# Causal row maximum in one masked reduction per tile, and the exact feed-forward as one straight pass over all token blocks with a tile-by-tile tail

A Trainium2 kernel in raw Bass, reviewed for correctness before it was run.

## The reference

~~~python
import numpy as np
import jax
import jax.numpy as jnp
def _softmax(x, axis=-1):
    return jax.nn.softmax(x, axis=axis)
def _gelu(x):
    return jax.nn.gelu(x, approximate=True)
def _silu(x):
    return jax.nn.silu(x)
def _sigmoid(x):
    return jax.nn.sigmoid(x)
def _layernorm(x, axis=-1, eps=1e-05):
    m = jnp.mean(x, axis=axis, keepdims=True)
    v = jnp.var(x, axis=axis, keepdims=True)
    return (x - m) / jnp.sqrt(v + eps)
def _scatter_add(tgt, idx, src, axis=0):
    return tgt.at[idx].add(src)
def _segment_sum(src, seg, n):
    return jax.ops.segment_sum(src, seg, n)
kernel_name = 'mk_seq_postln_d1_jaxref_r4_a786d5'
def setup_inputs(seed: int=0):
    np.random.seed(seed)
    _w = jnp.asarray
    def _L0_attn_setup():
        import jax, jax.numpy as jnp
        import numpy as np
        B, N, E, H = (2, 512, 256, 16)
        D = E // H
        LN_EPS = 1e-05
        key = jax.random.key(seed)
        k1, k2 = jax.random.split(key)
        x = jax.random.normal(k1, (B, N, E), dtype=jnp.float32)
        gamma = jnp.ones((E,), dtype=jnp.float32)
        beta = jnp.zeros((E,), dtype=jnp.float32)
        w_qkv = jax.random.normal(k2, (3 * E, E), dtype=jnp.float32) * E ** (-0.5)
        return {'x': x, 'gamma': gamma, 'beta': beta, 'w_qkv': w_qkv}
    _L0_attn_in = _L0_attn_setup()
    def _L0_ffn_setup():
        import jax, jax.numpy as jnp
        import numpy as np
        D_IN, D_HID = (256, 1024)
        def _ternary(key, shape):
            return jax.random.randint(key, shape, -1, 2).astype(jnp.float32)
        def _tlin(x, w, s):
            return jnp.einsum('bsi,oi->bso', x, w) * s
        key = jax.random.key(seed)
        ks = jax.random.split(key, 12)
        inv = lambda fan: 1.0 / np.sqrt(fan).astype(np.float32)
        return {'x': jax.random.normal(ks[0], (4, 512, D_IN), dtype=jnp.float32), 'w1_w': _ternary(ks[1], (D_HID, D_IN)), 'w1_s': jax.random.uniform(ks[2], (D_HID,), dtype=jnp.float32) * inv(D_IN), 'w2_w': _ternary(ks[3], (D_HID, D_IN)), 'w2_s': jax.random.uniform(ks[4], (D_HID,), dtype=jnp.float32) * inv(D_IN), 'h1_w': _ternary(ks[5], (D_HID, D_HID)), 'h1_s': jax.random.uniform(ks[6], (D_HID,), dtype=jnp.float32) * inv(D_HID), 'h2_w': _ternary(ks[7], (D_HID, D_HID)), 'h2_s': jax.random.uniform(ks[8], (D_HID,), dtype=jnp.float32) * inv(D_HID), 'w3_w': _ternary(ks[9], (D_IN, D_HID)), 'w3_s': jax.random.uniform(ks[10], (D_IN,), dtype=jnp.float32) * inv(D_HID)}
    _L0_ffn_in = _L0_ffn_setup()
    _d = {'L0_attn_x': _L0_attn_in['x'], 'L0_attn_gamma': _L0_attn_in['gamma'], 'L0_attn_beta': _L0_attn_in['beta'], 'L0_attn_w_qkv': _L0_attn_in['w_qkv'], 'L0_ffn_w1_w': _L0_ffn_in['w1_w'], 'L0_ffn_w1_s': _L0_ffn_in['w1_s'], 'L0_ffn_w2_w': _L0_ffn_in['w2_w'], 'L0_ffn_w2_s': _L0_ffn_in['w2_s'], 'L0_ffn_h1_w': _L0_ffn_in['h1_w'], 'L0_ffn_h1_s': _L0_ffn_in['h1_s'], 'L0_ffn_h2_w': _L0_ffn_in['h2_w'], 'L0_ffn_h2_s': _L0_ffn_in['h2_s'], 'L0_ffn_w3_w': _L0_ffn_in['w3_w'], 'L0_ffn_w3_s': _L0_ffn_in['w3_s']}
    _x0 = _d['L0_attn_x']
    _d['L0_attn_x'] = jax.random.normal(jax.random.fold_in(jax.random.key(seed), 1), (1, 4096, 256), dtype=_x0.dtype)
    del _x0
    return _d
def reference(L0_attn_x, L0_attn_gamma, L0_attn_beta, L0_attn_w_qkv, L0_ffn_w1_w, L0_ffn_w1_s, L0_ffn_w2_w, L0_ffn_w2_s, L0_ffn_h1_w, L0_ffn_h1_s, L0_ffn_h2_w, L0_ffn_h2_s, L0_ffn_w3_w, L0_ffn_w3_s):
    def _L0_attn_ref(x, gamma, beta, w_qkv):
        import jax, jax.numpy as jnp
        import numpy as np
        B, N, E, H = (2, 512, 256, 16)
        D = E // H
        LN_EPS = 1e-05
        b, n, e = x.shape
        h, d = (H, E // H)
        mu = jnp.mean(x, axis=-1, keepdims=True)
        var = jnp.mean(jnp.square(x - mu), axis=-1, keepdims=True)
        xn = (x - mu) * jax.lax.rsqrt(var + LN_EPS) * gamma + beta
        qkv = jnp.einsum('bne,fe->bnf', xn, w_qkv)
        q, k, v = jnp.split(qkv, 3, axis=-1)
        def to_heads(t):
            return t.reshape(b, n, h, d).transpose(0, 2, 1, 3)
        q = to_heads(q) * d ** (-0.5)
        k = to_heads(k)
        v = to_heads(v)
        sim = jnp.einsum('bhqd,bhkd->bhqk', q, k)
        causal_mask = jnp.triu(jnp.ones((n, n), dtype=bool), k=1)
        neg = -jnp.finfo(sim.dtype).max
        sim = jnp.where(causal_mask, neg, sim)
        attn = jax.nn.softmax(sim, axis=-1)
        out = jnp.einsum('bhqk,bhkd->bhqd', attn, v)
        return out.transpose(0, 2, 1, 3).reshape(b, n, h * d)
    def _L0_ffn_ref(x, w1_w, w1_s, w2_w, w2_s, h1_w, h1_s, h2_w, h2_s, w3_w, w3_s):
        import jax, jax.numpy as jnp
        import numpy as np
        D_IN, D_HID = (256, 1024)
        def _ternary(key, shape):
            return jax.random.randint(key, shape, -1, 2).astype(jnp.float32)
        def _tlin(x, w, s):
            return jnp.einsum('bsi,oi->bso', x, w) * s
        h = jax.nn.silu(_tlin(x, w1_w, w1_s)) * _tlin(x, w2_w, w2_s)
        h = jax.nn.gelu(_tlin(h, h1_w, h1_s), approximate=False)
        h = jax.nn.gelu(_tlin(h, h2_w, h2_s), approximate=False)
        return _tlin(h, w3_w, w3_s)
    x = L0_attn_x
    x = _layernorm(x + _L0_attn_ref(x, L0_attn_gamma, L0_attn_beta, L0_attn_w_qkv), axis=-1)
    x = _layernorm(x + _L0_ffn_ref(x, L0_ffn_w1_w, L0_ffn_w1_s, L0_ffn_w2_w, L0_ffn_w2_s, L0_ffn_h1_w, L0_ffn_h1_s, L0_ffn_h2_w, L0_ffn_h2_s, L0_ffn_w3_w, L0_ffn_w3_s), axis=-1)
    return x
_drawn_inputs = setup_inputs
def setup_inputs(seed=0):
    import zlib
    import numpy as np
    out = dict(_drawn_inputs(seed))
    spreads = {'L0_attn_gamma': (1.0, 0.2), 'L0_attn_beta': (0.0, 0.1)}
    factors = {'L0_ffn_w1_w': 8.0,
     'L0_ffn_w1_s': 8.0,
     'L0_ffn_w2_w': 8.0,
     'L0_ffn_w2_s': 8.0,
     'L0_ffn_h1_w': 8.0,
     'L0_ffn_h1_s': 8.0,
     'L0_ffn_h2_w': 8.0,
     'L0_ffn_h2_s': 8.0,
     'L0_ffn_w3_w': 8.0,
     'L0_ffn_w3_s': 8.0}
    for name, (base, spread) in spreads.items():
        noise = np.random.default_rng([zlib.crc32(name.encode()), seed]).standard_normal(out[name].shape)
        drawn = base * np.exp(spread * noise) if base else spread * noise
        out[name] = jnp.asarray(drawn.astype(out[name].dtype))
    for name, factor in factors.items():
        out[name] = (out[name] * factor).astype(out[name].dtype)
    return out
~~~

## The kernel before

This version passed the check below.

Parts that the change does not touch are left out, as marked.

~~~python
import concourse.bass as bass
from concourse import mybir
from contextlib import ExitStack
fp32 = mybir.dt.float32
fp32r = mybir.dt.float32r
int32 = mybir.dt.int32
ALU = mybir.AluOpType
ACT = mybir.ActivationFunctionType
AX = mybir.AxisListType
S, E, H, FF = 4096, 256, 16, 1024
D = E // H
P = 128
EC, FC = E // P, FF // P
QB = 512
NJ = S // QB
TI = QB // P
G, GH = 4, 4
GE = GH * D
NB = G * NJ
VH = 2 * GH
NU = G // 2 * NJ
LOW_BITS = 12
WC = 2048
EPS = 1e-5
MASK = -1e30
VW = D + 1
HALF = P // 2
NK, NKA = 12, 8
NQ, NQA = 6, 2
NV = 9
NM = 2
NX = 6
NPB = 3
NRING = 7
MAX_AHEAD = 3
STACK_AHEAD = 8.0
INTRO_QK = 3
def tiles_of(B):
    return TI * (B % NJ + 1)
START = [sum(tiles_of(b) for b in range(B)) for B in range(NB + 1)]
STEPS = [(B, t) for B in range(NB) for t in range(tiles_of(B))]
# ... lines 42 to 151 left out
PLAN = Schedule()
def block_kernel(nc, x, gamma, beta, wqk, wv, w1, s1, w2, s2, h1w, h1s, h2w, h2s, w3, s3, out):
    with ExitStack() as ctx:
        def sb(name, shape, dt=fp32):
            return ctx.enter_context(nc.sbuf_tensor(name, shape, dt))
# ... lines 157 to 159 left out
        KB = sb("KB", [P, NK - NKA, 2, QB], fp32r)
        QX = sb("QX", [P, NQ - NQA, 2, QB], fp32r)
# ... lines 162 to 164 left out
        early_load = [ctx.enter_context(nc.semaphore(f"early_load{n}")) for n in range(3)]
        low_bits = sb("low_bits", [1, 1], int32)
        banks = [ctx.enter_context(nc.psum_tensor(f"bank{i}", [P, 512], fp32)) for i in range(8)]
# ... lines 168 to 174 left out
        with nc.Else():
            nc.all_engine_barrier()
            feed_forward(nc, w1, s1, w2, s2, h1w, h1s, h2w, h2s, w3, s3, out, xres, ident, eps, banks)
def clear(nc, sems):
    for s in sems:
        nc.gpsimd.sem_clear(s)
    nc.all_engine_barrier()
def attend(nc, x, gamma, beta, wqk, wv, xres, ident, eps, KB, QX, banks, ff_weights, low_bits, early):
    with ExitStack() as ctx:
        def sem(name):
            return ctx.enter_context(nc.semaphore(name))
        def sb(name, shape, dt=fp32):
            return ctx.enter_context(nc.sbuf_tensor(name, shape, dt))
        xnT = sb("xnT", [P, EC, S])
        KA = sb("KA", [P, NKA, 2, QB], fp32r)
        QA = sb("QA", [P, NQA, 2, QB], fp32r)
        MR = sb("MR", [P, NM, QB], fp32r)
        ones = sb("ones", [P, 2, P], fp32r)
        V = sb("V", [P, NV * TI, VH, VW])
        PR = sb("PR", [P, NPB, GH, QB])
        wg = sb("wg", [P, 2, EC, 2 * GE])
        wvg = sb("wvg", [P, G // 2, EC, 2 * GE])
        qk_hi = sb("qk_hi", [P, QB], fp32r)
        qk_lo = sb("qk_lo", [P, QB], fp32r)
        qk_sb = sb("qk_sb", [P, QB])
        acc_sb = sb("acc_sb", [P, QB])
        pm = sb("pm", [P, 2, TI, 2, 2, NJ + 1])
        rowmax = sb("rowmax", [P, NX, TI, 2, 2])
        mneg = sb("mneg", [P, TI, P], fp32r)
        below = sb("below", [P, P])
        masked = sb("masked", [P, 2, 2, P])
        sums = sb("sums", [P, TI, GH, VW])
        recip = sb("recip", [P, TI, GH, 1])
        qscale = sb("qscale", [P, 1])
        picked = sb("picked", [P, 2])
        gb = sb("gb", [P, 2, EC])
        stats = sb("stats", [P, TI, 6])
        mv = sb("mv", [P, NJ, TI, 2])
        std = sb("std", [P, NJ, TI, 1])
        rstd = sb("rstd", [P, NJ, TI, 1])
        low_part = sb("low_part", [P, 1])
        low_max = sb("low_max", [P, 1], int32)
        xn = PR[:, NPB - 1, :, :].rearrange("p h q -> p (h q)").rearrange("p (s i e) -> p s i e", s=2, i=TI)
        chunks = [xnT[:, 0, WC * slot:WC * (slot + 1)].bitcast(int32) for slot in range(2)]
        low_row = masked[0:1, 0, 0, :]
        ored = xnT[:, 1, 0:WC].bitcast(int32)
        ACC = banks[NRING]
        const_load = sem("const_load")
        wg_load = [sem(f"wg_load{g}") for g in range(G)]
        x_load = [sem(f"x_load{c}") for c in range(NJ)]
        zeroed = sem("zeroed")
        consts = sem("consts")
        picked_done = sem("picked_done")
        ones_done = sem("ones_done")
# ... lines 229 to 265 left out
            n = B % NK
            return KA[:, n, :, :] if n < NKA else KB[:, n - NKA, :, :]
        def q_slot(B):
            n = B % NQ
            return QA[:, n, :, :] if n < NQA else QX[:, n - NQA, :, :]
        def rows(a):
            return slice(HALF * a, HALF * (a + 1))
        def chunk_block(B, c):
            return B - B % NJ + c
        def own_before(B, i, p):
            if i > 0:
                return B, maxima_of(B).index((i - 1, B % NJ, p))
            return (B - 1, maxima_of(B - 1).index((TI - 1, (B - 1) % NJ, p))) if B > 0 else None
        def v_tile(B, t):
            return TI * (v_unit(chunk_block(B, t // TI)) % NV) + t % TI
        def ring_bank(*use):
            return banks[PLAN.bank[use]]
        def st_count(s, h):
            return GH * s + h + 1
        def mx_count(B, n, a):
            return 2 * PLAN.index[B, n] + a + 1
        def stack_count(B):
            return 8 * 16 * (B + 1)
        CUTS = [0]
# ... lines 290 to 299 left out
        def _(sp):
            def stack(B):
# ... lines 302 to 311 left out
                for a in range(2):
                    fill(B, a, qk_lo, (1, 3), (2, 3), lo_stacked)
            def fill(B, a, part, q_rows, k_rows, done):
                for to, at, stacked_rows in ((q_slot(B), 0, q_rows), (k_slot(B), GE, k_rows)):
                    for r in stacked_rows:
# ... lines 317 to 351 left out
            sp.wait_ge(or_done, n_chunks + 2)
            sp.dma_start(low_row[:, :], low_part[:, :]).then_inc(row_load, 16)
            sp.wait_ge(hi_stacked, stack_count(NB - 1))
            sp.wait_ge(lo_stacked, stack_count(NB - 1))
            for g in range(2, G):
                sp.wait_ge(wg_load[g], 16)
        @block.gpsimd
        def _(pool):
            pool.memset(ident[:, :], 0.0).then_inc(zeroed, 1)
            pool.memset(below[:, :], 0.0).then_inc(zeroed, 1)
            pool.memset(qscale[:, :], float(D) ** -0.5).then_inc(zeroed, 1)
            pool.memset(eps[:, :], EPS).then_inc(consts, 1)
            pool.wait_ge(zeroed, 3)
            pool.affine_select(out=ident[:, :], in_=ident[:, :], compare_op=ALU.not_equal, fill=1.0, base=0,
                               pattern=[[-1, P]], channel_multiplier=1).then_inc(consts, 1)
            pool.affine_select(out=below[:, :], in_=below[:, :], compare_op=ALU.is_ge, fill=MASK, base=0,
                               pattern=[[-1, P]], channel_multiplier=1).then_inc(consts, 1)
            pool.affine_select(out=qscale[:, :], in_=qscale[:, :], compare_op=ALU.is_gt, fill=1.0, base=GE,
                               pattern=[[0, 1]], channel_multiplier=-1).then_inc(consts, 1)
            pool.memset(V[:, :, :, D:VW], 1.0).then_inc(consts, 1)
            pool.memset(mneg[:, :, :].bitcast(fp32), 0.0).then_inc(consts, 1)
            pool.memset(pm[:, :, 0, :, :, 1:2], -3.0e38).then_inc(consts, 1)
            def split(B):
                pool.wait_ge(qk_copied, B + 1)
                if B >= 1:
                    pool.wait_ge(lo_stacked, stack_count(B - 1))
                pool.tensor_tensor(qk_lo[:, :], qk_sb[:, :], qk_hi[:, :].bitcast(fp32), ALU.subtract)\
                    .then_inc(lo_done, 1)
            def cut(s):
                off = offset(*STEPS[s])
                pool.wait_ge(exp_done, st_count(s, GH - 1))
                corner = PR[:, s % NPB, :, off:off + P]
                pool.affine_select(out=corner, in_=corner, compare_op=ALU.is_ge, fill=0.0, base=0,
                                   pattern=[[0, GH], [1, P]], channel_multiplier=-1).then_inc(cut_done, 1)
            def attention_out(B):
                g, j = divmod(B, NJ)
                pool.wait_ge(recip_done, B + 1)
                attn = sums[:, :, :, 0:D]
                pool.tensor_tensor(attn, attn, recip[:, :, :, :].broadcast_to([P, TI, GH, D]), ALU.mult)\
                    .then_inc(attn_done, 1)
                pool.wait_ge(attn_done, B + 1)
                own = xres[:, TI * j:TI * (j + 1), GE * g:GE * (g + 1)].rearrange("p i (h d) -> p i h d", h=GH)
                pool.tensor_tensor(own, own, attn, ALU.add)\
                    .then_inc(res_done, 1)
            for op in PLAN.ops:
# ... lines 397 to 400 left out
                if op[0] == "score" and op[2] == 1:
# ... lines 402 to 404 left out
                    if (B, t) == (NB - 1, 0):
                        for dst, w, loaded in early:
                            pool.dma_start(dst, w.rearrange("(c p) f -> p c f", p=P)).then_inc(loaded, 16)
            for dst, w, loaded in early:
                pool.wait_ge(loaded, 16)
        @block.scalar
        def _(act):
            def deviation(c):
                act.wait_ge(stat_done, 2 * TI * (c + 1))
                act.activation(std[:, c, :, :], mv[:, c, :, 1:2], ACT.Sqrt, bias=eps[:, :]).then_inc(std_done, 1)
            def copy_xnt(c):
                for f in range(EC):
                    act.wait_ge(xnt_ready, EC * c + f + 1)
                    act.activation(xnT[:, f, QB * c:QB * (c + 1)], ring_bank("norm", c, f)[:, :], ACT.Identity,
                                   scale=gb[:, 0, f:f + 1], bias=gb[:, 1, f:f + 1]).then_inc(xnt_done, 1)
            def high_part(B):
                act.wait_ge(qk_ready, B + 1)
# ... lines 422 to 424 left out
                act.activation(qk_hi[:, :], ring_bank("qk", B)[:, :], ACT.Copy,
                               scale=qscale[:, :]).then_inc(hi_done, 1)
                act.activation(qk_sb[:, :], ring_bank("qk", B)[:, :], ACT.Copy, scale=qscale[:, :])\
                   .then_inc(qk_copied, 1)
# ... lines 429 to 461 left out
            act.wait_ge(const_load, 32)
            act.wait_ge(consts, 6)
            for op in PLAN.ops:
                if op[0] == "stat":
# ... lines 466 to 481 left out
        def _(dve):
            def statistics(c):
# ... lines 484 to 486 left out
                for i in range(TI):
                    dve.bn_stats(stats[:, i, :], xres[:, TI * c + i, :]).then_inc(stat_done, 1)
                dve.wait_ge(stat_done, 2 * TI * c + TI)
                for i in range(TI):
                    dve.bn_aggr(mv[:, c, i, :], stats[:, i, :]).then_inc(stat_done, 1)
            def inverse(c):
                dve.wait_ge(std_done, c + 1)
                dve.reciprocal(rstd[:, c, :, :], std[:, c, :, :]).then_inc(rstd_done, 1)
            def normalise(c):
                dve.wait_ge(rstd_done, c + 1)
                if c >= 2:
                    dve.wait_ge(xnt_ready, EC * (c - 1))
                for i in range(TI):
                    dve.tensor_scalar(xn[:, c % 2, i, :], xres[:, TI * c + i, :], mv[:, c, i, 0:1],
                                      rstd[:, c, i, :], ALU.subtract, ALU.mult).then_inc(xn_done, 1)
            def maximum(B, n):
                i, c, p = maxima_of(B)[n]
                if n == 0 and B >= 2:
                    dve.wait_ge(rowmax_done, B - 1)
                for a in range(2):
                    bank = ring_bank("unit", B, n, a)
                    dve.wait_ge(mx_ready, mx_count(B, n, a))
                    if c < B % NJ:
                        dve.reduce_max(pm[:, B % 2, i, a, p, 2 + c:3 + c], bank[:, :], AX.X).then_inc(mx_done, 1)
                        continue
                    before = own_before(B, i, p)
                    if before:
                        dve.wait_ge(mx_done, mx_count(*before, a))
                    if i > 0:
                        dve.reduce_max(pm[:, B % 2, i, a, p, 1:2], bank[:, 0:P * i], AX.X)
                    dve.tensor_tensor_reduce(out=masked[:, p, a, :], in0=bank[:, P * i:P * (i + 1)], in1=below[:, :],
                                             scale=1.0, scalar=-3.0e38, op0=ALU.add, op1=ALU.max,
                                             accum_out=pm[:, B % 2, i, a, p, 0:1]).then_inc(mx_done, 1)
            def row_maximum(B):
                dve.wait_ge(mx_done, mx_count(B, len(maxima_of(B)) - 1, 1))
                if B >= NX:
                    dve.wait_ge(mneg_done, B - NX + 1)
                dve.tensor_reduce(rowmax[:, B % NX, :, :, :], pm[:, B % 2, :, :, :, 0:B % NJ + 2], axis=AX.X, op=ALU.max)\
                   .then_inc(rowmax_done, 1)
            def negate_maximum(B):
                dve.wait_ge(rowmax_done, B + 1)
                if B >= 1:
                    dve.wait_ge(mt_ready, B)
                column = mneg[:, :, :].rearrange("q i (a y p s) -> q i a y p s", a=2, p=2, s=2)
                dve.tensor_scalar(column[:, :, :, 0, :, 0], rowmax[:, B % NX, :, :, :], -1.0, None, ALU.mult)\
                   .then_inc(mneg_hi, 1)
                dve.wait_ge(mneg_hi, B + 1)
# ... lines 534 to 536 left out
            def invert_sums(B):
                dve.wait_ge(sums_done, B + 1)
                dve.reciprocal(recip[:, :, :, :], sums[:, :, :, D:VW]).then_inc(recip_done, 1)
            def test_weights():
                dve.wait_ge(first_chunk, 16)
# ... lines 542 to 546 left out
                dve.wait_ge(or_done, n_chunks - 1)
                dve.tensor_scalar(ored, ored, 2 ** LOW_BITS - 1, None, ALU.bitwise_and).then_inc(or_done, 1)
                dve.wait_ge(or_done, n_chunks)
                dve.tensor_reduce(low_max[:, :], ored, axis=AX.X, op=ALU.max).then_inc(or_done, 1)
                dve.wait_ge(or_done, n_chunks + 1)
                dve.tensor_copy(low_part[:, :], low_max[:, :]).then_inc(or_done, 1)
                dve.wait_ge(row_load, 16)
                dve.tensor_reduce(low_bits[:, :], low_row[:, :], axis=AX.X, op=ALU.max).then_inc(or_done, 1)
                dve.wait_ge(or_done, n_chunks + 3)
            def constants():
                dve.memset(ACC[:, :], 0.0).then_inc(acc_zero, 1)
                dve.wait_ge(consts, 2)
                pairs = ident[:, :].rearrange("q (a y p s) -> q p y a s", a=2, p=2, s=2)
                for p in range(2):
                    dve.tensor_reduce(picked[:, p:p + 1], pairs[:, p, 0, :, :], axis=AX.XY, op=ALU.max)\
                       .then_inc(picked_done, 1)
                for p in range(2):
                    dve.wait_ge(picked_done, p + 1)
                    dve.tensor_copy(ones[:, p, :], picked[:, p:p + 1].broadcast_to([P, P])).then_inc(ones_done, 1)
            constants()
            dve.wait_ge(consts, 7)
            for op in PLAN.ops:
                if op[0] == "stat":
                    statistics(op[1])
                if op[0] == "inverse":
                    inverse(op[1])
                if op[0] == "scale":
                    normalise(op[1])
                if op[0] == "unit":
                    maximum(op[1], op[2])
# ... lines 577 to 585 left out
        def _(pe):
            def ring_free(*use):
# ... lines 588 to 592 left out
                if former[0] == "unit":
                    pe.wait_ge(mx_done, mx_count(*former[1:]))
                if former[0] == "norm":
                    pe.wait_ge(xnt_done, EC * former[1] + former[2] + 1)
# ... lines 597 to 612 left out
            def project_qk(B):
                g, j = divmod(B, NJ)
                if j == 0:
                    pe.wait_ge(wg_load[g], 32 if g < 2 else 16)
                if B < INTRO_QK:
                    pe.wait_ge(xnt_done, EC * (B + 1))
# ... lines 619 to 656 left out
            def score(s, p):
# ... lines 658 to 667 left out
                for a in range(2):
                    h = 2 * p + a
                    pe.matmul(ring_bank("score", s, h)[:, off:QB], k_slot(chunk_block(B, t // TI))[rows(a), p, keys],
                              q_slot(B)[rows(a), p, off:QB], start=False, stop=True).then_inc(st_ready, 1)
            def product(s):
                B, t = STEPS[s]
# ... lines 674 to 685 left out
            def transpose_acc(B):
# ... lines 687 to 691 left out
                last.then_inc(at_ready, 1)
            pe.wait_ge(consts, 2)
            pe.wait_ge(ones_done, 2)
            pe.wait_ge(acc_zero, 1)
# ... lines 696 to 706 left out
                if op[0] == "score":
                    score(op[1], op[2])
                if op[0] == "av":
                    product(op[1])
                if op[0] == "acc":
                    transpose_acc(op[1])
def feed_forward_exact(nc, w1, s1, w2, s2, h1w, h1s, h2w, h2s, w3, s3, out, xres, ident, eps, banks,
                       x1T, early, early_load):
    with ExitStack() as ctx:
        sems = []
        def sem(name, kept=False):
            s = ctx.enter_context(nc.semaphore("e_" + name))
            if not kept:
                sems.append(s)
            return s
        def sb(name, shape, dt=fp32):
            return ctx.enter_context(nc.sbuf_tensor("e_" + name, shape, dt))
        NB = 4
        NR, NTMP = 6, 4
        RING, TB = banks[0:NR], banks[6:8]
        UNITS = 3 * FC
        NS = 2 * TI
        NY = 3 * TI
        w1_sb, w2_sb, w3_sb = early
        h1_sb = sb("h1_sb", [P, FC, FF], fp32r)
        h2_sb = sb("h2_sb", [P, FC, FF], fp32r)
        s_sb = sb("s_sb", [P, 4, FC])
# ... lines 734 to 736 left out
        y = sb("y", [P, TI, E])
        stats = sb("stats", [P, TI, 6])
        mv = sb("mv", [P, TI, 2])
        std = sb("std", [P, TI, 1])
        rstd = sb("rstd", [P, TI, 1])
        ystats = sb("y_stats", [P, TI, 6])
        ymv = sb("y_mv", [P, TI, 2])
        ystd = sb("y_std_sb", [P, TI, 1])
        yrstd = sb("y_rstd_sb", [P, TI, 1])
        h_load = [sem(f"h_load{i}", kept=True) for i in range(2)]
        s_load = sem("s_load")
        x1_stat = sem("x1_stat")
        x1_std = sem("x1_std")
        x1_rstd = sem("x1_rstd")
        x1_done = sem("x1_done")
        x1_kept = sem("x1_kept")
        x1t_ready = sem("x1t_ready")
        x1t_hi = sem("x1t_hi")
        x1t_lo = sem("x1t_lo")
# ... lines 756 to 762 left out
        y_ready = sem("y_ready")
        y_done = sem("y_done")
        y_stat = sem("y_stat")
        y_std = sem("y_std")
        y_rstd = sem("y_rstd")
        o_done = sem("o_done")
        stored = sem("stored")
        def unit(T, n):
            return UNITS * T + n
        def program(b):
            block = ctx_b.enter_context(nc.Block())
            @block.sync
            def _(sp):
                for v, s in enumerate((s1, s2, h1s, h2s)):
                    sp.dma_start(s_sb[:, v, :], s).then_inc(s_load, 16)
                sp.dma_start(s3_sb[:, :], s3.rearrange("(o e) -> o e", o=1).broadcast_to([P, E])).then_inc(s_load, 16)
                for T in range(NB):
                    sp.wait_ge(o_done, T + 1)
                    sp.dma_start(out_v[bass.ds(NB * b + T, 1), :, :, :].rearrange("o p t e -> p (o t) e"),
                                 y[:, :, :]).then_inc(stored, 16)
                sp.wait_ge(stored, 16 * NB)
            @block.gpsimd
            def _(pool):
                for dst, w, loaded in ((h1_sb, h1w, h_load[0]), (h2_sb, h2w, h_load[1])):
                    pool.dma_start(dst[:, :, :], w.rearrange("(c p) f -> p c f", p=P)).then_inc(loaded, 16)
            @block.scalar
            def _(act):
                def std_x1(T):
                    act.wait_ge(x1_stat, NS * (T + 1))
                    act.activation(std[:, :, :], mv[:, :, 1:2], ACT.Sqrt, bias=eps[:, :]).then_inc(x1_std, 1)
                def std_y(T):
                    act.wait_ge(y_stat, NY * (T + 1))
                    act.activation(ystd[:, :, :], ymv[:, :, 1:2], ACT.Sqrt, bias=eps[:, :]).then_inc(y_std, 1)
                def copy_x1T(T):
                    for f in range(EC):
                        act.wait_ge(x1t_ready, EC * T + f + 1)
                        act.activation(x1T[:, 0, f, :], TB[f][:, :], ACT.Copy).then_inc(x1t_hi, 1)
                def gated_hi(T, o):
                    act.wait_ge(glu_done, FC * T + o + 1)
                    act.activation(hid[:, T % 2, 0, o, :], tmp[:, unit(T, o) % NTMP, :], ACT.Copy).then_inc(hi_done, 1)
                def tmp_free(u):
                    if u >= NTMP:
                        act.wait_ge(parts_done, u - NTMP + 1)
# ... lines 806 to 808 left out
                for T in range(NB):
                    for o in range(FC):
                        act.wait_ge(glu_ready, FC * T + o + 1)
                        tmp_free(unit(T, o))
                        act.activation(tmp[:, unit(T, o) % NTMP, :], RING[2 * (o % 3)][:, :], ACT.Silu,
                                       scale=s_sb[:, 0, o:o + 1]).then_inc(silu_done, 1)
                        if o > 0:
                            gated_hi(T, o - 1)
                    gated_hi(T, FC - 1)
                    for n in range(2 * FC):
# ... lines 819 to 821 left out
                        act.activation(tmp[:, u % NTMP, :], RING[(4 + n) % NR][:, :], ACT.Gelu,
                                       scale=s_sb[:, 2 + n // FC, n % FC:n % FC + 1]).then_inc(gelu_done, 1)
                        if n == 4:
                            if T > 0:
                                std_y(T - 1)
                            if T < NB - 1:
                                std_x1(T + 1)
                    if T < NB - 1:
                        copy_x1T(T + 1)
                std_y(NB - 1)
            @block.vector
            def _(dve):
                def tokens(T):
                    return [xres[:, bass.ds(TI * NB * b + TI * T + i, 1), :].rearrange("p o e -> p (o e)")
                            for i in range(TI)]
                def x1_statistics(T):
                    for i in range(TI):
                        dve.bn_stats(stats[:, i, :], tokens(T)[i]).then_inc(x1_stat, 1)
                    dve.wait_ge(x1_stat, NS * T + TI)
                    for i in range(TI):
                        dve.bn_aggr(mv[:, i, :], stats[:, i, :]).then_inc(x1_stat, 1)
                def x1_normalise(T):
                    dve.wait_ge(x1_std, T + 1)
                    if T >= 2:
                        dve.wait_ge(stored, 16 * (T - 1))
                    dve.reciprocal(rstd[:, :, :], std[:, :, :]).then_inc(x1_rstd, 1)
                    dve.wait_ge(x1_rstd, T + 1)
                    for i in range(TI):
                        dve.tensor_scalar(y[:, i, :], tokens(T)[i], mv[:, i, 0:1], rstd[:, i, :],
                                          ALU.subtract, ALU.mult).then_inc(x1_done, 1)
                    for i in range(TI):
                        own = tokens(T)[i]
                        dve.tensor_scalar(own, own, mv[:, i, 0:1], rstd[:, i, :],
                                          ALU.subtract, ALU.mult).then_inc(x1_kept, 1)
                def x1T_low(T):
                    for f in range(EC):
# ... lines 858 to 860 left out
                def low_part(u, buffer, c):
                    dve.wait_ge(hi_done, u + 1)
                    dve.tensor_tensor(hid[:, buffer, 1, c, :], tmp[:, u % NTMP, :],
                                      hid[:, buffer, 0, c, :].bitcast(fp32), ALU.subtract).then_inc(parts_done, 1)
                def y_read(T):
                    if T > 0:
                        dve.wait_ge(stored, 16 * T)
                    for i in range(TI):
                        dve.wait_ge(y_ready, TI * T + i + 1)
                        dve.tensor_tensor(y[:, i, :], RING[2 + i][:, 0:E], s3_sb[:, :], ALU.mult).then_inc(y_done, 1)
                def y_statistics(T):
                    for i in range(TI):
                        dve.wait_ge(y_done, TI * T + i + 1)
                        dve.wait_ge(x1_kept, TI * T + i + 1)
                        dve.tensor_tensor(y[:, i, :], y[:, i, :], tokens(T)[i], ALU.add).then_inc(y_stat, 1)
                    for i in range(TI):
                        dve.wait_ge(y_stat, NY * T + i + 1)
                        dve.bn_stats(ystats[:, i, :], y[:, i, :]).then_inc(y_stat, 1)
                    dve.wait_ge(y_stat, NY * T + 2 * TI)
                    for i in range(TI):
                        dve.bn_aggr(ymv[:, i, :], ystats[:, i, :]).then_inc(y_stat, 1)
                def y_normalise(T):
                    dve.wait_ge(y_std, T + 1)
                    dve.reciprocal(yrstd[:, :, :], ystd[:, :, :]).then_inc(y_rstd, 1)
                    dve.wait_ge(y_rstd, T + 1)
                    for i in range(TI):
                        last = dve.tensor_scalar(y[:, i, :], y[:, i, :], ymv[:, i, 0:1], yrstd[:, i, :],
                                                 ALU.subtract, ALU.mult)
                    last.then_inc(o_done, 1)
                def y_last():
                    T = NB - 1
                    dve.wait_ge(stored, 16 * T)
                    for i in range(TI):
                        dve.wait_ge(y_ready, TI * T + i + 1)
                        dve.tensor_tensor(y[:, i, :], RING[2 + i][:, 0:E], s3_sb[:, :], ALU.mult).then_inc(y_done, 1)
                        dve.wait_ge(y_done, TI * T + i + 1)
                        dve.wait_ge(x1_kept, TI * T + i + 1)
                        dve.tensor_tensor(y[:, i, :], y[:, i, :], tokens(T)[i], ALU.add).then_inc(y_stat, 1)
                        dve.wait_ge(y_stat, NY * T + 3 * i + 1)
                        dve.bn_stats(ystats[:, i, :], y[:, i, :]).then_inc(y_stat, 1)
                        dve.wait_ge(y_stat, NY * T + 3 * i + 2)
                        dve.bn_aggr(ymv[:, i, :], ystats[:, i, :]).then_inc(y_stat, 1)
                x1_statistics(0)
                x1_normalise(0)
                x1T_low(0)
                dve.wait_ge(s_load, 16 * 5)
                for T in range(NB):
                    if T > 0:
                        y_read(T - 1)
                    for o in range(FC):
                        u = unit(T, o)
                        dve.wait_ge(silu_done, FC * T + o + 1)
                        dve.scalar_tensor_tensor(out=tmp[:, u % NTMP, :], in0=RING[2 * (o % 3) + 1][:, :],
                                                 scalar=s_sb[:, 1, o:o + 1], in1=tmp[:, u % NTMP, :],
                                                 op0=ALU.mult, op1=ALU.mult).then_inc(glu_done, 1)
                        if o > 0:
                            low_part(u - 1, T % 2, o - 1)
# ... lines 918 to 925 left out
                        low_part(u, buffer, n % FC)
                        if n == 2 and T < NB - 1:
                            x1_statistics(T + 1)
                        if n == 5 and T > 0:
                            y_normalise(T - 1)
                        if n == 9 and T < NB - 1:
                            x1_normalise(T + 1)
                    if T < NB - 1:
                        x1T_low(T + 1)
                y_last()
                y_normalise(NB - 1)
            @block.tensor
            def _(pe):
                def transpose_x1(T):
                    pe.wait_ge(x1_done, TI * (T + 1))
                    for f in range(EC):
                        for i in range(TI):
                            last = pe.transpose(TB[f][:, P * i:P * (i + 1)], y[:, i, P * f:P * (f + 1)], ident[:, :])
                        last.then_inc(x1t_ready, 1)
                transpose_x1(0)
                for loaded in early_load:
                    pe.wait_ge(loaded, 16)
                for T in range(NB):
                    for o in range(FC):
                        if T > 0 and o in (1, 2):
                            pe.wait_ge(y_done, TI * (T - 1) + 2 * o)
                        if o >= 3:
                            pe.wait_ge(glu_done, FC * T + o - 2)
# ... lines 954 to 959 left out
                                                     x1T[:, part, c, :], start=(c == 0 and part == 0),
                                                     stop=(c == EC - 1 and part == 1))
                        last.then_inc(glu_ready, 1)
                    for n in range(2 * FC):
                        layer, o = divmod(n, FC)
                        w = (h1_sb, h2_sb)[layer]
                        if n == 0:
                            pe.wait_ge(glu_done, FC * T + NR)
                        if T == 0 and o == 0:
                            pe.wait_ge(h_load[layer], 16 * b + 16)
                        if n >= NR:
                            pe.wait_ge(gelu_done, 2 * FC * T + n - NR + 1)
                        for c in range(FC):
                            if o == 0:
                                pe.wait_ge(parts_done, unit(T, FC * layer) + c + 1)
                            for part in range(2):
                                last = pe.matmul(RING[(4 + n) % NR][:, :], w[:, c, P * o:P * (o + 1)],
                                                 hid[:, (T + layer) % 2, part, c, :], start=(c == 0 and part == 0),
                                                 stop=(c == FC - 1 and part == 1))
# ... lines 979 to 985 left out
                    for i, c in order:
                        if i == 0:
                            pe.wait_ge(parts_done, unit(T, 2 * FC) + c + 1)
                        for part in range(2):
                            last = pe.matmul(RING[2 + i][:, 0:E], hid[:, T % 2, part, c, P * i:P * (i + 1)],
                                             w3_sb[:, c, :], start=(c == 0 and part == 0),
                                             stop=(c == FC - 1 and part == 1))
                        if c == FC - 1:
                            last.then_inc(y_ready, 1)
        out_v = out.rearrange("o (b t p) e -> b p (o t) e", p=P, t=TI)
        with nc.Fori(0, NJ // NB) as b:
            with ExitStack() as ctx_b:
                program(b)
            clear(nc, sems)
def feed_forward(nc, w1, s1, w2, s2, h1w, h1s, h2w, h2s, w3, s3, out, xres, ident, eps, banks):
    with ExitStack() as ctx:
        sems = []
        def sem(name, kept=False):
            s = ctx.enter_context(nc.semaphore(name))
            if not kept:
                sems.append(s)
            return s
        def sb(name, shape, dt=fp32):
            return ctx.enter_context(nc.sbuf_tensor(name, shape, dt))
        NB = 1
# ... lines 1011 to 1031 left out
        NR = 6
        RING, TB = banks[0:NR], banks[6:8]
        NS, NY = 2 * TI, 3 * TI
# ... lines 1035 to 1053 left out
        stored = sem("stored")
        def program(b):
            block = ctx_b.enter_context(nc.Block())
            @block.sync
            def _(sp):
                for T in range(NB):
                    sp.wait_ge(o_done, T + 1)
                    sp.dma_start(out_v[bass.ds(NB * b + T, 1), :, :, :].rearrange("o p t e -> p (o t) e"),
                                 o_sb[:, T, :, :]).then_inc(stored, 16)
                sp.wait_ge(stored, 16 * NB)
            @block.scalar
            def _(act):
# ... lines 1066 to 1069 left out
                def std_x1(T):
                    act.wait_ge(x1_stat, NS * (T + 1))
                    act.activation(std[:, :, :], mv[:, :, 1:2], ACT.Sqrt, bias=eps[:, :]).then_inc(x1_std, 1)
                def std_y(T):
                    act.wait_ge(y_stat, NY * (T + 1))
# ... lines 1075 to 1213 left out
_OUTS = [((1, S, E), "float32")]
def kernel(**inputs):
# ... lines 1216 to 1237 left out
    for name, a in laid.items():
        a = _np.ascontiguousarray(a)
        arrays[f"in_{name}_dram"] = a
        args.append(nc.dram_tensor(f"in_{name}_dram", a.shape, _mybir.dt.from_np(a.dtype), kind="ExternalInput").ap())
    for i, (shape, dtype) in enumerate(_OUTS):
        args.append(nc.dram_tensor(f"out_{i}_dram", shape, _mybir.dt.from_np(_np.dtype(dtype)), kind="ExternalOutput").ap())
# ... lines 1244 to 1247 left out
~~~

## The change

The causal mask becomes a [128, 512] constant, so one `tensor_tensor_reduce` covers every key a query tile may see in its own chunk. It writes its elementwise result back into the PSUM bank. The `masked` scratch, one column of `pm` and the extra partial maximum all go, and the weight test's row moves into `below`. The exact feed-forward drops its two-trip hardware loop and semaphore clears, runs all eight token blocks in sequence, loads `h1`/`h2` once, and normalises and stores the last block one 128-token tile at a time so that the tail overlaps.

~~~diff
--- before.py
+++ after.py
@@ -197,13 +197,12 @@
         qk_hi = sb("qk_hi", [P, QB], fp32r)
         qk_lo = sb("qk_lo", [P, QB], fp32r)
         qk_sb = sb("qk_sb", [P, QB])
         acc_sb = sb("acc_sb", [P, QB])
-        pm = sb("pm", [P, 2, TI, 2, 2, NJ + 1])
+        pm = sb("pm", [P, 2, TI, 2, 2, NJ])
         rowmax = sb("rowmax", [P, NX, TI, 2, 2])
         mneg = sb("mneg", [P, TI, P], fp32r)
-        below = sb("below", [P, P])
-        masked = sb("masked", [P, 2, 2, P])
+        below = sb("below", [P, QB])
         sums = sb("sums", [P, TI, GH, VW])
         recip = sb("recip", [P, TI, GH, 1])
         qscale = sb("qscale", [P, 1])
         picked = sb("picked", [P, 2])
@@ -215,9 +214,9 @@
         low_part = sb("low_part", [P, 1])
         low_max = sb("low_max", [P, 1], int32)
         xn = PR[:, NPB - 1, :, :].rearrange("p h q -> p (h q)").rearrange("p (s i e) -> p s i e", s=2, i=TI)
         chunks = [xnT[:, 0, WC * slot:WC * (slot + 1)].bitcast(int32) for slot in range(2)]
-        low_row = masked[0:1, 0, 0, :]
+        low_row = below[0:1, 0:P]
         ored = xnT[:, 1, 0:WC].bitcast(int32)
         ACC = banks[NRING]
         const_load = sem("const_load")
         wg_load = [sem(f"wg_load{g}") for g in range(G)]
@@ -271,12 +270,8 @@
         def rows(a):
             return slice(HALF * a, HALF * (a + 1))
         def chunk_block(B, c):
             return B - B % NJ + c
-        def own_before(B, i, p):
-            if i > 0:
-                return B, maxima_of(B).index((i - 1, B % NJ, p))
-            return (B - 1, maxima_of(B - 1).index((TI - 1, (B - 1) % NJ, p))) if B > 0 else None
         def v_tile(B, t):
             return TI * (v_unit(chunk_block(B, t // TI)) % NV) + t % TI
         def ring_bank(*use):
             return banks[PLAN.bank[use]]
@@ -363,15 +358,14 @@
             pool.memset(eps[:, :], EPS).then_inc(consts, 1)
             pool.wait_ge(zeroed, 3)
             pool.affine_select(out=ident[:, :], in_=ident[:, :], compare_op=ALU.not_equal, fill=1.0, base=0,
                                pattern=[[-1, P]], channel_multiplier=1).then_inc(consts, 1)
-            pool.affine_select(out=below[:, :], in_=below[:, :], compare_op=ALU.is_ge, fill=MASK, base=0,
-                               pattern=[[-1, P]], channel_multiplier=1).then_inc(consts, 1)
+            pool.affine_select(out=below[:, :], in_=below[:, :], compare_op=ALU.is_ge, fill=MASK, base=QB - P,
+                               pattern=[[-1, QB]], channel_multiplier=1).then_inc(consts, 1)
             pool.affine_select(out=qscale[:, :], in_=qscale[:, :], compare_op=ALU.is_gt, fill=1.0, base=GE,
                                pattern=[[0, 1]], channel_multiplier=-1).then_inc(consts, 1)
             pool.memset(V[:, :, :, D:VW], 1.0).then_inc(consts, 1)
             pool.memset(mneg[:, :, :].bitcast(fp32), 0.0).then_inc(consts, 1)
-            pool.memset(pm[:, :, 0, :, :, 1:2], -3.0e38).then_inc(consts, 1)
             def split(B):
                 pool.wait_ge(qk_copied, B + 1)
                 if B >= 1:
                     pool.wait_ge(lo_stacked, stack_count(B - 1))
@@ -506,23 +500,19 @@
                 for a in range(2):
                     bank = ring_bank("unit", B, n, a)
                     dve.wait_ge(mx_ready, mx_count(B, n, a))
                     if c < B % NJ:
-                        dve.reduce_max(pm[:, B % 2, i, a, p, 2 + c:3 + c], bank[:, :], AX.X).then_inc(mx_done, 1)
+                        dve.reduce_max(pm[:, B % 2, i, a, p, 1 + c:2 + c], bank[:, :], AX.X).then_inc(mx_done, 1)
                         continue
-                    before = own_before(B, i, p)
-                    if before:
-                        dve.wait_ge(mx_done, mx_count(*before, a))
-                    if i > 0:
-                        dve.reduce_max(pm[:, B % 2, i, a, p, 1:2], bank[:, 0:P * i], AX.X)
-                    dve.tensor_tensor_reduce(out=masked[:, p, a, :], in0=bank[:, P * i:P * (i + 1)], in1=below[:, :],
-                                             scale=1.0, scalar=-3.0e38, op0=ALU.add, op1=ALU.max,
+                    own = bank[:, 0:P * (i + 1)]
+                    dve.tensor_tensor_reduce(out=own, in0=own, in1=below[:, QB - P * (i + 1):QB], scale=1.0,
+                                             scalar=-3.0e38, op0=ALU.add, op1=ALU.max,
                                              accum_out=pm[:, B % 2, i, a, p, 0:1]).then_inc(mx_done, 1)
             def row_maximum(B):
                 dve.wait_ge(mx_done, mx_count(B, len(maxima_of(B)) - 1, 1))
                 if B >= NX:
                     dve.wait_ge(mneg_done, B - NX + 1)
-                dve.tensor_reduce(rowmax[:, B % NX, :, :, :], pm[:, B % 2, :, :, :, 0:B % NJ + 2], axis=AX.X, op=ALU.max)\
+                dve.tensor_reduce(rowmax[:, B % NX, :, :, :], pm[:, B % 2, :, :, :, 0:B % NJ + 1], axis=AX.X, op=ALU.max)\
                    .then_inc(rowmax_done, 1)
             def negate_maximum(B):
                 dve.wait_ge(rowmax_done, B + 1)
                 if B >= 1:
@@ -563,9 +553,9 @@
                 for p in range(2):
                     dve.wait_ge(picked_done, p + 1)
                     dve.tensor_copy(ones[:, p, :], picked[:, p:p + 1].broadcast_to([P, P])).then_inc(ones_done, 1)
             constants()
-            dve.wait_ge(consts, 7)
+            dve.wait_ge(consts, 6)
             for op in PLAN.ops:
                 if op[0] == "stat":
                     statistics(op[1])
                 if op[0] == "inverse":
@@ -712,17 +702,13 @@
                     transpose_acc(op[1])
 def feed_forward_exact(nc, w1, s1, w2, s2, h1w, h1s, h2w, h2s, w3, s3, out, xres, ident, eps, banks,
                        x1T, early, early_load):
     with ExitStack() as ctx:
-        sems = []
-        def sem(name, kept=False):
-            s = ctx.enter_context(nc.semaphore("e_" + name))
-            if not kept:
-                sems.append(s)
-            return s
+        def sem(name):
+            return ctx.enter_context(nc.semaphore("e_" + name))
         def sb(name, shape, dt=fp32):
             return ctx.enter_context(nc.sbuf_tensor("e_" + name, shape, dt))
-        NB = 4
+        NB = NJ
         NR, NTMP = 6, 4
         RING, TB = banks[0:NR], banks[6:8]
         UNITS = 3 * FC
         NS = 2 * TI
@@ -742,9 +728,9 @@
         ystats = sb("y_stats", [P, TI, 6])
         ymv = sb("y_mv", [P, TI, 2])
         ystd = sb("y_std_sb", [P, TI, 1])
         yrstd = sb("y_rstd_sb", [P, TI, 1])
-        h_load = [sem(f"h_load{i}", kept=True) for i in range(2)]
+        h_load = [sem(f"h_load{i}") for i in range(2)]
         s_load = sem("s_load")
         x1_stat = sem("x1_stat")
         x1_std = sem("x1_std")
         x1_rstd = sem("x1_rstd")
@@ -768,20 +754,22 @@
         o_done = sem("o_done")
         stored = sem("stored")
         def unit(T, n):
             return UNITS * T + n
-        def program(b):
+        def program():
             block = ctx_b.enter_context(nc.Block())
             @block.sync
             def _(sp):
                 for v, s in enumerate((s1, s2, h1s, h2s)):
                     sp.dma_start(s_sb[:, v, :], s).then_inc(s_load, 16)
                 sp.dma_start(s3_sb[:, :], s3.rearrange("(o e) -> o e", o=1).broadcast_to([P, E])).then_inc(s_load, 16)
-                for T in range(NB):
+                for T in range(NB - 1):
                     sp.wait_ge(o_done, T + 1)
-                    sp.dma_start(out_v[bass.ds(NB * b + T, 1), :, :, :].rearrange("o p t e -> p (o t) e"),
-                                 y[:, :, :]).then_inc(stored, 16)
-                sp.wait_ge(stored, 16 * NB)
+                    sp.dma_start(out_v[T, :, :, :], y[:, :, :]).then_inc(stored, 16)
+                for i in range(TI):
+                    sp.wait_ge(o_done, NB + i)
+                    sp.dma_start(out_v[NB - 1, :, i, :], y[:, i, :]).then_inc(stored, 16)
+                sp.wait_ge(stored, 16 * (NB - 1 + TI))
             @block.gpsimd
             def _(pool):
                 for dst, w, loaded in ((h1_sb, h1w, h_load[0]), (h2_sb, h2w, h_load[1])):
                     pool.dma_start(dst[:, :, :], w.rearrange("(c p) f -> p c f", p=P)).then_inc(loaded, 16)
@@ -792,8 +780,11 @@
                     act.activation(std[:, :, :], mv[:, :, 1:2], ACT.Sqrt, bias=eps[:, :]).then_inc(x1_std, 1)
                 def std_y(T):
                     act.wait_ge(y_stat, NY * (T + 1))
                     act.activation(ystd[:, :, :], ymv[:, :, 1:2], ACT.Sqrt, bias=eps[:, :]).then_inc(y_std, 1)
+                def std_last(i):
+                    act.wait_ge(y_stat, NY * (NB - 1) + 3 * (i + 1))
+                    act.activation(ystd[:, i, :], ymv[:, i, 1:2], ACT.Sqrt, bias=eps[:, :]).then_inc(y_std, 1)
                 def copy_x1T(T):
                     for f in range(EC):
                         act.wait_ge(x1t_ready, EC * T + f + 1)
                         act.activation(x1T[:, 0, f, :], TB[f][:, :], ACT.Copy).then_inc(x1t_hi, 1)
@@ -827,14 +818,14 @@
                             if T < NB - 1:
                                 std_x1(T + 1)
                     if T < NB - 1:
                         copy_x1T(T + 1)
-                std_y(NB - 1)
+                for i in range(TI):
+                    std_last(i)
             @block.vector
             def _(dve):
                 def tokens(T):
-                    return [xres[:, bass.ds(TI * NB * b + TI * T + i, 1), :].rearrange("p o e -> p (o e)")
-                            for i in range(TI)]
+                    return [xres[:, TI * T + i, :] for i in range(TI)]
                 def x1_statistics(T):
                     for i in range(TI):
                         dve.bn_stats(stats[:, i, :], tokens(T)[i]).then_inc(x1_stat, 1)
                     dve.wait_ge(x1_stat, NS * T + TI)
@@ -886,21 +877,25 @@
                     for i in range(TI):
                         last = dve.tensor_scalar(y[:, i, :], y[:, i, :], ymv[:, i, 0:1], yrstd[:, i, :],
                                                  ALU.subtract, ALU.mult)
                     last.then_inc(o_done, 1)
-                def y_last():
+                def y_last(i):
                     T = NB - 1
-                    dve.wait_ge(stored, 16 * T)
-                    for i in range(TI):
-                        dve.wait_ge(y_ready, TI * T + i + 1)
-                        dve.tensor_tensor(y[:, i, :], RING[2 + i][:, 0:E], s3_sb[:, :], ALU.mult).then_inc(y_done, 1)
-                        dve.wait_ge(y_done, TI * T + i + 1)
-                        dve.wait_ge(x1_kept, TI * T + i + 1)
-                        dve.tensor_tensor(y[:, i, :], y[:, i, :], tokens(T)[i], ALU.add).then_inc(y_stat, 1)
-                        dve.wait_ge(y_stat, NY * T + 3 * i + 1)
-                        dve.bn_stats(ystats[:, i, :], y[:, i, :]).then_inc(y_stat, 1)
-                        dve.wait_ge(y_stat, NY * T + 3 * i + 2)
-                        dve.bn_aggr(ymv[:, i, :], ystats[:, i, :]).then_inc(y_stat, 1)
+                    dve.wait_ge(y_ready, TI * T + i + 1)
+                    dve.tensor_tensor(y[:, i, :], RING[2 + i][:, 0:E], s3_sb[:, :], ALU.mult).then_inc(y_done, 1)
+                    dve.wait_ge(y_done, TI * T + i + 1)
+                    dve.wait_ge(x1_kept, TI * T + i + 1)
+                    dve.tensor_tensor(y[:, i, :], y[:, i, :], tokens(T)[i], ALU.add).then_inc(y_stat, 1)
+                    dve.wait_ge(y_stat, NY * T + 3 * i + 1)
+                    dve.bn_stats(ystats[:, i, :], y[:, i, :]).then_inc(y_stat, 1)
+                    dve.wait_ge(y_stat, NY * T + 3 * i + 2)
+                    dve.bn_aggr(ymv[:, i, :], ystats[:, i, :]).then_inc(y_stat, 1)
+                def normalise_last(i):
+                    dve.wait_ge(y_std, NB + i)
+                    dve.reciprocal(yrstd[:, i, :], ystd[:, i, :]).then_inc(y_rstd, 1)
+                    dve.wait_ge(y_rstd, NB + i)
+                    dve.tensor_scalar(y[:, i, :], y[:, i, :], ymv[:, i, 0:1], yrstd[:, i, :],
+                                      ALU.subtract, ALU.mult).then_inc(o_done, 1)
                 x1_statistics(0)
                 x1_normalise(0)
                 x1T_low(0)
                 dve.wait_ge(s_load, 16 * 5)
@@ -931,10 +926,14 @@
                         if n == 9 and T < NB - 1:
                             x1_normalise(T + 1)
                     if T < NB - 1:
                         x1T_low(T + 1)
-                y_last()
-                y_normalise(NB - 1)
+                dve.wait_ge(stored, 16 * (NB - 1))
+                for i in range(TI):
+                    y_last(i)
+                    if i > 0:
+                        normalise_last(i - 1)
+                normalise_last(TI - 1)
             @block.tensor
             def _(pe):
                 def transpose_x1(T):
                     pe.wait_ge(x1_done, TI * (T + 1))
@@ -965,9 +964,9 @@
                         w = (h1_sb, h2_sb)[layer]
                         if n == 0:
                             pe.wait_ge(glu_done, FC * T + NR)
                         if T == 0 and o == 0:
-                            pe.wait_ge(h_load[layer], 16 * b + 16)
+                            pe.wait_ge(h_load[layer], 16)
                         if n >= NR:
                             pe.wait_ge(gelu_done, 2 * FC * T + n - NR + 1)
                         for c in range(FC):
                             if o == 0:
@@ -992,12 +991,10 @@
                                              stop=(c == FC - 1 and part == 1))
                         if c == FC - 1:
                             last.then_inc(y_ready, 1)
         out_v = out.rearrange("o (b t p) e -> b p (o t) e", p=P, t=TI)
-        with nc.Fori(0, NJ // NB) as b:
-            with ExitStack() as ctx_b:
-                program(b)
-            clear(nc, sems)
+        with ExitStack() as ctx_b:
+            program()
 def feed_forward(nc, w1, s1, w2, s2, h1w, h1s, h2w, h2s, w3, s3, out, xres, ident, eps, banks):
     with ExitStack() as ctx:
         sems = []
         def sem(name, kept=False):
~~~

## The check

The check is the build for the chip, then a run in the instruction-level simulator with its race detector on. The run must end, and the outputs must be finite and agree with the reference within bounds. The ways it can end:

A. it passes
B. a data race: two accesses to the same memory (SBUF, PSUM or DRAM) that nothing orders, a PSUM bank conflict among them
C. a semaphore race: a wait that different increments can meet, or an increment or clear that is not ordered with a wait and can change what the wait sees
D. deadlock or hang: instructions wait on each other for ever, whether the build finds the cycle, the simulator stops, or the run times out
E. NaN or inf turns up in an output or on the way
F. wrong values: finite, but they differ from the reference by more than the check allows
G. a read of memory that was never written or still holds another tile's data, or an access out of bounds
H. the build refuses the kernel: no space, an operand or instruction that the hardware rules do not allow, or a check of the builder such as low-precision accumulation
I. the chip stops the program with an error

## The review, before the run

**Mask geometry.** `below` keeps 0 where `384 + p - col >= 0`. Tile `i` reads `below[:, QB - P*(i+1):QB]`, so key `j` sits at column `512 - 128(i+1) + j`. The condition becomes `j <= 128*i + p`, which is exactly causal for i = 0..3.

**`pm` columns.** Slot 0 holds the own chunk and slots 1+c the earlier chunks, with c ≤ 6, so the top index is 7 in a width of 8. `row_maximum` reads `0:B % NJ + 1`, and every one of those slots is written in that block. The removed -3e38 memset is therefore no longer needed. For `B % NJ == 0` the reduction now has length 1, a new shape. The old code already reduced a fully contiguous `pm` at `B % NJ == 7` without its axes being merged, so the reduced axis appears to be kept.

**In-place PSUM write.** The output is fp32, with one PSUM input and one SBUF input, as the hardware allows. DVE starts after `mx_ready`. PE reuses the bank only after `pe.wait_ge(mx_done, mx_count(*former[1:]))`, and that increment sits on the writing instruction. The columns read are the union of the two ranges read before, so nothing unwritten is touched. By the Trainium skill's PSUM page, VectorE writes leave the accumulate bits alone, so later matmuls see the same bit state as before.

**Removed `own_before` wait.** It ordered only writes to `masked`, which is gone. Reuse of `pm` is still held by `rowmax_done` at `n == 0`, and `row_maximum` waits for the block's last `mx_done`.

**`consts`.** The increments are eps, ident, below, qscale, V and mneg, which makes 6. DVE and ACT both wait for 6, and PE for 2.

**`low_row` inside `below`.** This place deserves the least trust, because a DMA now writes into a constant and the call site of `test_weights` is not shown.
- The DMA follows `or_done >= n_chunks + 2`, which a later DVE instruction raises, so earlier DVE reads of `below` are finished.
- DVE then waits for `row_load`, so any later read would follow the DMA.
- The bytes are row 0, columns 0..127, whose mask value is 0. With ternary weights times 8, the low 12 bits are zero, so the DMA writes 0.0 there. Even an early test would leave the mask intact.

**Exact feed-forward counts (NB = 8).**
- `y_stat`: 12 per block. `std_last(i)` waits for 84 + 3(i+1), which matches the three increments of each `y_last(i)`.
- `y_std`: 7 from `std_y`, then 8 + i. `normalise_last(i)` waits for `NB + i`.
- `y_rstd` and `o_done`: 7 from `y_normalise`, then 8 + i. Both waits match.
- `stored`: 7 × 16 = 112 before the tail, and 112 + 64 = 176 at the end, equal to `16 * (NB - 1 + TI)`. No tail store can be issued before DVE passes its wait for 112, because each needs `o_done >= 8`.
- `h_load` is raised once to 16 and waited for at 16. `s_load` reaches 80 and is waited for at 80.

**Reuse in the tail.** `ystd`, `yrstd`, `ymv` and `y` were last used by `y_normalise(6)` and its store, and the wait for 112 orders that. Tile stores read `y[:, i, :]` while DVE works on another `i`, so the bytes are disjoint. The order `y_last(i)`, `normalise_last(i-1)` has no cycle with ACT.

**Longer run.** Blocks 4 to 7 repeat the steady state of blocks 1 to 3: `hid` goes by T % 2, and 24 units per block is a multiple of `NTMP`. Counts grow monotonically, so no clear is needed. `h_load` was already left uncleared.

**Shapes and space.** `xres[:, TI*T+i, :]` reaches index 31 of 32. `out_v[T]` is [128, 4, 256], matching `y`. SBUF use falls by 640 bytes per partition (`below` +1536, `masked` -2048, `pm` -128).

Chances: A 88%, B 4%, C 2%, D 1%, E 0.5%, F 2%, G 1%, H 1%, I 0.5%.

Forecast: A

## The result

The version passed the check. It also gave the right result on a Trainium2 chip.

## Which parts matter

Each of these was run through the same check:

- the change without its part at lines 524 to 724 (from `dve.tensor_reduce(rowmax[:, B % NX, :, :, :], pm[:, B % 2, :, :, :, 0:`) of the kernel before: was refused by the build ("IndexError: slice (Some(0), Some(9), None) for dimension 5 is out of range [0, 8] for [128, 2, 4, 2, 2, 8] /   line 168, in block_kernel: attend(nc, x, gamma, beta, wqk, wv, xres, ident, eps, KB, QX, banks, (w1, w2, h1w, h2w, w3), low_bits, /   line 475, in attend: @block.vector")

## Why

The riskiest numeric place is the row maximum, where the mask's geometry and the columns of `pm` must fit each other.
- `below` is zero where `384 + p - col >= 0`. Tile i reads `below[:, QB - P * (i + 1):QB]`, so key j sits at column 512 − 128(i+1) + j and is kept exactly when j ≤ 128i + p.
- Slot 0 of `pm` holds the own chunk and slots 1 + c the earlier ones, with c at most 6. `row_maximum` reads `0:B % NJ + 1`, which is only what that block wrote.

The run with a part left out shows how tightly these are tied. `pm` was narrowed to 8 columns while the old `0:B % NJ + 2` stayed. At B % NJ = 7 that slice is 0:9, and the build refused it: `slice (Some(0), Some(9), None) for dimension 5 is out of range [0, 8]`. For smaller B % NJ the old slice fits, and would have read one column that the block does not write. In the first block that column would never have been written, since its memset (for i = 0) and the old `reduce_max` into it (for i > 0) are gone (not run).

The in-place write needs the bank until the reduction ends. PE takes it back after `pe.wait_ge(mx_done, mx_count(*former[1:]))`, and `mx_done` is raised by the writing instruction itself. Raising it on an earlier instruction would have let a matmul meet the write (not run). By the PSUM page of the Trainium skill, VectorE writes do not alter the accumulate bits, so later matmuls with `start=False` see the same bit state as before. The data are no longer the same: where a bit is set, such a matmul adds onto what DVE wrote, so the bank's next group must first be reset by a matmul with the start flag; those matmuls are in lines left out. The removed `own_before` wait guarded only `masked`, which no longer exists.

`consts` now gets six increments: eps, ident, below, qscale, V, mneg. Pool has issued all six before it defines `split`. DVE reaches its wait after `constants()`, so a wait still at 7 would have had no seventh increment to meet and would have hung (not run). The run with a part left out kept that 7 as well, but the build stopped at the slice, so it says nothing about the wait.

`low_row` now shares `below`, which DVE reads. The DMA into it follows `or_done` at `n_chunks + 2`, which comes from a DVE instruction. DVE then waits for `row_load`. Earlier and later mask reads are therefore both ordered. Only i = 3 reads columns 0 to 127. With ternary weights times 8, the value stored there is 0.0, equal to the mask.

In the feed-forward tail the counts meet exactly.
- `y_stat`: `std_last(i)` waits for 84 + 3(i+1), and each `y_last(i)` raises three.
- `y_std` and `o_done` stand at 7 before the tail and are waited for at 8 + i.
- `stored` reaches 112 for the first seven blocks and 176 at the end. DVE waits for 112 before it touches `y`, and no tail store can come before `o_done` is 8.

Each tile's store reads `y[:, i, :]`, while DVE has moved on to another i. A wait for fewer earlier stores would have let DVE overwrite `y` while its store was still in flight (not run).

Some things stay open. The place where `test_weights` is called and the condition that chooses the exact branch are in lines left out. Weights with nonzero low bits, which would put a nonzero value in the mask row, were not run. No run isolates the in-place write, the `consts` count or the tail.

## On a chip

The chip run gave the right result, so the in-place PSUM reduction held there at least once, and so did the tail if the exact branch ran, whose condition is not shown. The check itself lists a PSUM bank conflict among its failures, and the skill's PSUM page says the hardware does not arbitrate one. Nothing shown tells how often the chip run was repeated.

## The review in hindsight

The forecast was right. What decided it was closing each moved resource with numbers. For the reduction it gave "the top index is 7 in a width of 8" and "every one of those slots is written in that block". These are the two facts that tie the narrower `pm` to the shorter slice, and the run with the part left out failed on the first of them. It also traced bank reuse to `mx_done` on the writing instruction, and counted `consts`, `y_stat`, `y_std`, `o_done` and `stored` to their last values.

It chose `low_row` as the place of least trust and closed it from two sides: by order through `or_done` and `row_load`, and by value, since the DMA writes 0.0 over a zero. The second argument holds only where the low 12 bits of the weights are zero, as they are for the ternary weights of this check. The review names those weights, but does not say that with nonzero low bits the mask would stay right only if every read of that row came before the DMA; ordering the two is not enough, and the call site is not shown. The forecast does not depend on that.

## What to carry to other kernels

When a change narrows a buffer, find every slice of it and work out the largest bound over all trips. Here one slice left at its old end reached 9 in a width of 8, and only at B % NJ = 7. When a VectorE instruction starts to write its result back into a PSUM bank, check that the bank's release is raised by that same instruction, by a later VectorE compute instruction, or behind a wait or an explicit drain that covers the write, not by an earlier instruction. By the PSUM page, the write itself leaves the accumulate bits alone, so a later matmul without the start flag adds onto the written values where a bit is set: check that the bank's next group begins with one that resets the bits.
